# A change to a kernel

A Trainium2 kernel in raw Bass. Each change is traced through the code before it is run; then its result is given, and at the end why.

## The inputs

From the reference program:

~~~python
kernel_name = 'mk_gps_d2_gnn_r8_e6cf32'
~~~

The reference program's inputs, by name, type and shape:

~~~text
x: float32 [1250, 512]
src: int32 [41250]
dst: int32 [41250]
L0_gnn_Ws_self: float32 [3, 512, 512]
L0_gnn_Ws_neigh: float32 [3, 512, 512]
L0_gnn_bs: float32 [3, 512]
L0_mix_Wq: float32 [512, 512]
L0_mix_Wkv: float32 [1024, 512]
L0_ffn_ln_g: float32 [512]
L0_ffn_ln_b: float32 [512]
L0_ffn_Wq: float32 [512, 512]
L0_ffn_Wk: float32 [512, 512]
L0_ffn_Wv: float32 [512, 512]
L0_ffn_Wo: float32 [512, 512]
L0_ffn_qn_g: float32 [64]
L0_ffn_kn_g: float32 [64]
L0_ffn_gate_W: float32 [512, 8]
L0_ffn_gate_b: float32 [8]
L0_ffn_W1: float32 [8, 512, 256]
L0_ffn_b1: float32 [8, 256]
L0_ffn_W2: float32 [8, 256, 512]
L0_ffn_b2: float32 [8, 512]
L1_gnn_weight: float32 [512, 512]
L1_mix_W_in: float32 [512, 512]
L1_mix_b_in: float32 [512]
L1_mix_Wq: float32 [64, 32]
L1_mix_Wk: float32 [64, 32]
L1_mix_Wv: float32 [64, 64]
L1_mix_W_out: float32 [512, 512]
L1_mix_b_out: float32 [512]
L1_ffn_router_w: float32 [512, 8]
L1_ffn_w1: float32 [8, 512, 256]
L1_ffn_b1: float32 [8, 256]
L1_ffn_w2: float32 [8, 256, 512]
L1_ffn_b2: float32 [8, 512]
~~~

## The kernel

This version passes the check below. Parts that the changes do not touch are left out, as marked.

~~~python
from contextlib import ExitStack
import numpy as np
import concourse.bass as bass
from concourse import mybir
F32 = mybir.dt.float32
F32R = mybir.dt.float32r
BF16 = mybir.dt.bfloat16
I32 = mybir.dt.int32
I16 = mybir.dt.int16
ALU = mybir.AluOpType
ACT = mybir.ActivationFunctionType
AX = mybir.AxisListType
N = 1250
D = 512
P = 125
T = N // P
KC = D // 128
EDGES = 41250
# ... lines 19 to 29 stand in the diff
EPS = 1e-5
EXACT_COUNT = 4000.0
SPANS = (slice(0, 112), slice(112, P))
class Chip:
    def __init__(self, nc, ctx):
        def sb(name, shape, dt):
            return ctx.enter_context(nc.sbuf_tensor(name, shape, dt))
        self.nc = nc
        self.in_use = []
        self.named = 0
        self.x = sb("x", [128, T, D], F32)
        self.ident = sb("ident", [128, 128], F32)
        self.ones = sb("ones", [128, 128], F32)
        self.inv_n = sb("inv_n", [128, T], F32)
        self.out_n = sb("out_n", [128, T], F32)
        self.gain = sb("gain", [128, 16], F32)
        self.small = sb("small", [128, 512], F32)
        self.ident_r = sb("ident_r", [P, 126], F32R)
        self.eps = sb("eps", [128, 1], F32)
        self.many = sb("many", [1, 2], I32)
        self.ps = ctx.enter_context(nc.psum_tensor("ps", [128, 8, 512], F32))
    def semaphore(self, name):
        self.named += 1
        handle = self.nc.alloc_semaphore(name=f"{name}_{self.named}")
        self.in_use.append(handle)
        return handle
    def recycle(self):
        self.nc.clear_and_free_semaphores(self.in_use)
        self.nc.all_engine_barrier()
        self.in_use = []
class Edges:
    def __init__(self, nc, ctx):
        def sb(name, shape, dt):
            return ctx.enter_context(nc.sbuf_tensor(name, shape, dt))
        with ExitStack() as early:
            self.ends = early.enter_context(nc.sbuf_tensor("ends", [SUPERS, 2, SUB * P], I32))
            self.f = early.enter_context(nc.sbuf_tensor("codes", [SUPERS, 4, SUB * P], F32))
            self.marks = early.enter_context(nc.sbuf_tensor("marks", [SUPERS, 3, WINDOWS], F32))
# ... lines 68 to 82 stand in the diff
    code = dstf
    least, most, number, up, down = (m.few[0:SUPERS, SUB * k:SUB * k + SUB] for k in range(5))
    wbase = m.marks[:, 0, :].unsqueeze(1).to_broadcast([SUPERS, SUB, WINDOWS])
    meets, side = (m.meets[:, k] for k in range(2))
    marks = m.marks[:, 1:3, :].rearrange("p a w -> p (a w)")
    ends = m.few[0:2 * WINDOWS, 15:16]
    wide = lambda x: x.unsqueeze(2).to_broadcast([SUPERS, SUB, WINDOWS])
    last, first, rows, before, bases, ones = (m.line[:, k, :] for k in range(6))
    loaded_x, loaded_e, const, iota, step, turned, maxed = map(c.semaphore, (
        "loaded_x", "loaded_e", "const", "iota", "step", "turned", "maxed"))
    LOCAL, CODE = 2 + 2 + 1, 2 + 2 + 2
    MARKS = CODE + 2 + 10
    with nc.Block() as block:
        @block.sync
        def _(sp):
            sp.dma_start(m.ends[:, 0, :], src.rearrange("(s e) -> s e", s=SUPERS)).then_inc(loaded_e, 16)
            sp.dma_start(m.ends[:, 1, :], dst.rearrange("(s e) -> s e", s=SUPERS)).then_inc(loaded_e, 16)
            for rows in SPANS:
                sp.dma_start(c.x[rows], x.rearrange("(t p) d -> p t d", p=P)[rows]).then_inc(loaded_x, 16)
            sp.wait_ge(loaded_x, 32)
        @block.gpsimd
        def _(pool):
            nc.gpsimd.memset(c.ident[:], 0.0).then_inc(const, 1)
            nc.gpsimd.memset(c.ones[:], 1.0).then_inc(const, 1)
            nc.gpsimd.iota(m.marks[:, 0, :], [[W, WINDOWS]], base=0, channel_multiplier=0,
                           allow_small_or_imprecise_dtypes=True).then_inc(const, 1)
            nc.gpsimd.iota(number, [[1, SUB]], base=0, channel_multiplier=SUB,
                           allow_small_or_imprecise_dtypes=True).then_inc(const, 1)
            pool.wait_ge(const, 4)
            nc.gpsimd.affine_select(out=c.ident[:], in_=c.ident[:], compare_op=ALU.not_equal, fill=1.0, base=0,
# ... lines 113 to 121 stand in the diff
            v.wait_ge(loaded_e, 32)
            link(nc.vector.tensor_copy(srcf, m.ends[:, 0, :]))
            link(nc.vector.tensor_copy(dstf, m.ends[:, 1, :]))
            link(nc.vector.tensor_scalar(tile, srcf, 1.0 / P, -float(P // 2) / P, ALU.mult, ALU.add))
            link(nc.vector.tensor_scalar(tile, tile, float(3 * 2 ** 22), float(-3 * 2 ** 22), ALU.add, ALU.add))
            link(nc.vector.scalar_tensor_tensor(local, tile, float(-P), srcf, ALU.mult, ALU.add))
            link(nc.vector.scalar_tensor_tensor(code, dstf, float(T), tile, ALU.mult, ALU.add))
            chunks = code.rearrange("p (j e) -> p j e", j=SUB)
            link(nc.vector.tensor_reduce(most, chunks, AX.X, ALU.max))
            link(nc.vector.tensor_reduce(least, chunks, AX.X, ALU.min))
            v.wait_ge(const, 5)
            link(nc.vector.tensor_scalar(least, least, float(1 - W), None, ALU.add))
            link(nc.vector.tensor_scalar(up, number, 1.0, None, ALU.add))
            link(nc.vector.tensor_scalar(down, number, -1.0, float(CHUNKS), ALU.mult, ALU.add))
            link(nc.vector.tensor_tensor(meets, wbase, wide(most), ALU.is_le))
            link(nc.vector.tensor_tensor(side, wbase, wide(least), ALU.is_ge))
            link(nc.vector.tensor_tensor(meets, meets, side, ALU.mult))
            link(nc.vector.tensor_tensor(side, meets, wide(up), ALU.mult))
            link(nc.vector.tensor_reduce(marks[:, 0:WINDOWS], side.rearrange("p j w -> p w j"), AX.X, ALU.max))
            link(nc.vector.tensor_tensor(side, meets, wide(down), ALU.mult))
# ... lines 142 to 149 stand in the diff
            v.wait_ge(turned, 8)
            link(nc.vector.tensor_copy(m.line[:, 0:2, :].rearrange("p a w -> p (a w)"), c.ps[0:1, 7, 0:2 * WINDOWS]))
            link(nc.vector.tensor_scalar(last, last, 1.0, None, ALU.max))
            link(nc.vector.tensor_scalar(first, first, -1.0, float(CHUNKS), ALU.mult, ALU.add))
            link(nc.vector.scalar_tensor_tensor(first, last, -1.0, first, ALU.add, ALU.min))
# ... lines 155 to 167 stand in the diff
            for k in range(6):
                pe.wait_ge(step, LOCAL if k < 3 else CODE)
                of = (local if k < 3 else code).rearrange("p (j e) -> p j e", j=SUB)
                nc.tensor.transpose(c.ps[0:P, k, 0:SUPERS], of[:, k % 3, :], c.ident[0:SUPERS, 0:SUPERS]).then_inc(turned, 1)
            pe.wait_ge(step, MARKS)
# ... lines 173 to 210 stand in the diff
                    v.wait_ge(inverted, 1)
                    nc.vector.tensor_tensor(shift, minus_mean, inverse, ALU.mult).then_inc(inverted, 1)
        @block.tensor
# ... lines 214 to 256 stand in the diff
                    act.wait_ge(kept[w % 3], 32 * (w // 3))
# ... lines 258 to 263 stand in the diff
                        nc.scalar.activation(nat[0:P, t, :], c.x[0:P, t, :], ACT.Identity, scale=inverse[:, t:t + 1],
                                             bias=shift[:, t:t + 1])
        @block.sync
        def _(sp):
            for w in range(WINDOWS):
                sp.wait_ge(window_free, w + 1)
                for rows in SPANS:
                    sp.dma_start(c.adj[rows, :, w * (W // T):(w + 1) * (W // T)].bitcast(F32), m.counts[rows, w % 3]).then_inc(kept[w % 3], 16)
            for k in range(3):
                sp.wait_ge(kept[k], 32 * ((WINDOWS + 2 - k) // 3))
def load_all(block, loads, loaded):
    @block.sync
    def _(sp):
        for to, of in loads:
            sp.dma_start(to, of).then_inc(loaded, 16)
        if loads:
            sp.wait_ge(loaded, 16 * len(loads))
def moments_of(c):
    return (c.small[0:P, 60:80].rearrange("p (t s) -> p t s", t=T), c.small[0:P, 0:60].rearrange("p (t s) -> p t s", t=T))
# ... lines 283 to 286 left out
def stage_layernorm(c, nat, to, gains=None, loads=(), twice=False, taken=False):
# ... lines 288 to 292 left out
    with ExitStack() as s:
        stats_done, moments, shifted, rooted, inverted, loaded, normal, made, copied, low_done, scaled = map(c.semaphore, (
            "stats_done", "moments", "shifted", "rooted", "inverted", "loaded", "normal", "made", "copied", "low_done", "scaled"))
        block = s.enter_context(nc.Block())
        if loads:
            load_all(block, loads, loaded)
        @block.scalar
        def _(act):
            for k in range(2 if twice else 1):
                act.wait_ge(shifted, k + 1)
                nc.scalar.activation(root, root, ACT.Sqrt).then_inc(rooted, 1)
            if gains is not None:
                act.wait_ge(loaded, 16 * len(loads))
            for g, (t0, n, k) in enumerate(tiles):
                act.wait_ge(made, g + 1)
                here, ps = to[0][:, k, t0 * P:(t0 + n) * P], c.ps[:, g % 8, 0:n * P]
                if gains is None:
                    nc.scalar.activation(here, ps, ACT.Copy).then_inc(copied, 1)
                else:
                    nc.scalar.activation(here, ps, ACT.Identity, scale=gains[0][:, k:k + 1], bias=gains[1][:, k:k + 1]).then_inc(copied, 1)
        @block.tensor
        def _(pe):
            for g, (t0, n, k) in enumerate(tiles):
                pe.wait_ge(normal, t0 + n)
                if g >= 8:
                    pe.wait_ge(copied if len(to) == 1 else low_done, g - 7)
                for j in range(n):
                    ins = nc.tensor.transpose(c.ps[:, g % 8, j * P:(j + 1) * P], nat[0:P, t0 + j, 128 * k:128 * k + 128],
                                              c.ident[0:P, 0:P])
                ins.then_inc(made, 1)
        @block.vector
        def _(v):
            if not taken:
                for t in range(T):
                    nc.vector.bn_stats(stats[:, t, :], of[0:P, t, :]).then_inc(stats_done, 1)
                for t in range(T):
                    v.wait_ge(stats_done, t + 1)
                    nc.vector.bn_aggr(mv[:, t, :], stats[:, t, :]).then_inc(moments, 1)
                v.wait_ge(moments, T)
            nc.vector.tensor_scalar(root, mv[:, :, 1], EPS, None, ALU.add).then_inc(shifted, 1)
            v.wait_ge(rooted, 1)
            nc.vector.reciprocal(inverse, root).then_inc(inverted, 1)
            v.wait_ge(inverted, 1)
# ... lines 336 to 346 left out
            for t in range(T):
                nc.vector.tensor_scalar(nat[0:P, t, :], of[0:P, t, :], mv[:, t, 0:1], inverse[:, t:t + 1],
                                        ALU.subtract, ALU.mult).then_inc(normal, 1)
            if len(to) == 2:
                for g, (t0, n, k) in enumerate(tiles):
                    v.wait_ge(copied, g + 1)
                    cols = slice(t0 * P, (t0 + n) * P)
                    nc.vector.tensor_tensor(to[1][:, k, cols], c.ps[:, g % 8, 0:n * P], to[0][:, k, cols].bitcast(F32),
                                            ALU.subtract).then_inc(low_done, 1)
def column(ap, n=KC):
    return ap.rearrange("(k p) -> p k", k=n)
class Graph:
    def __init__(self, c, ctx):
        def sb(name, shape, dt=F32):
            return ctx.enter_context(c.nc.sbuf_tensor("graph_" + name, shape, dt))
# ... lines 362 to 368 left out
        self.sums = flat[0:P, 3820:3820 + N]
        self.scratch = flat[:, 3820:3820 + 2 * 418].rearrange("p (a n) -> p a n", a=2)
    def place_mix(self, nc, ctx):
        def sb(name, shape, dt=F32):
            return ctx.enter_context(nc.sbuf_tensor("graph_" + name, shape, dt))
# ... lines 374 to 380 left out
RING = 6
# ... lines 382 to 401 left out
MIX_SLOT = number_mix()
IN_MIX_SLOT = list(MIX_SLOT)
def stage_linear(c, g, weights, small):
    nc = c.nc
    groups = [(t0, n, k) for t0, n in QUERIES for k in range(KC)]
# ... lines 407 to 409 left out
    with ExitStack() as s:
        (loaded0, loaded1, loaded2, loaded3, loaded_small, cleared, turned, high, low, w_turned, w_high, w_low, made, least, exped,
         elu_out, v_made, v_out, kv_done, summed, degree_made, degree_out, most_done) = map(c.semaphore, (
             "loaded0", "loaded1", "loaded2", "loaded3", "loaded_small", "cleared", "turned", "high", "low", "w_turned", "w_high",
             "w_low", "made", "least", "exped", "elu_out", "v_made", "v_out", "kv_done", "summed", "degree_made", "degree_out",
             "most_done"))
        loaded = (loaded0, loaded1, loaded2)
        block = s.enter_context(nc.Block())
# ... lines 418 to 422 left out
        def _(sp):
            sp.dma_start(g.other[:], wq.rearrange("(m p) n -> p m n", p=128)).then_inc(loaded0, 16)
            sp.wait_ge(turned, 12)
            sp.dma_start(g.raw, wk.rearrange("(m p) n -> p m n", p=128)).then_inc(loaded1, 16)
            for to, of in small:
                sp.dma_start(to, of).then_inc(loaded_small, 16)
            sp.wait_ge(w_turned, 4)
            sp.dma_start(g.other[:], wv.rearrange("(m p) n -> p m n", p=128)).then_inc(loaded2, 16)
            sp.wait_ge(w_turned, 8)
            sp.dma_start(g.raw, neigh.rearrange("(k p) n -> p k n", p=128)).then_inc(loaded3, 16)
            sp.wait_ge(loaded3, 16)
            sp.wait_ge(loaded_small, 16 * len(small))
        @block.gpsimd
        def _(pool):
            nc.gpsimd.memset(g.kv[:], 0.0).then_inc(cleared, 1)
            nc.gpsimd.memset(g.vo[:, :, :, 128:132], 1.0).then_inc(cleared, 1)
        @block.tensor
        def _(pe):
            def wait_for_slot(kind, k):
                before = MIX_SLOT[kind, k] - RING
                if before < 0:
                    return
                kind, k = IN_MIX_SLOT[before]
                if kind == "turn":
                    pe.wait_ge(low, k + 1)
                elif kind == "w":
                    pe.wait_ge(w_low, k + 1)
                elif kind == "q":
                    pe.wait_ge(elu_out, k + 1)
                elif kind == "k":
                    pe.wait_ge(elu_out, 12 + k + 1)
                elif kind == "v":
                    pe.wait_ge(v_out, k + 1)
            def turn_weights(z):
                pe.wait_ge(loaded[z], 16)
# ... lines 458 to 473 left out
            for i, (t0, n, k) in enumerate(groups):
# ... lines 475 to 478 left out
                ins.then_inc(turned, 1)
            turn_weights(0)
            for j, (m, c0, n) in enumerate(SIDES_OF_Q):
                if j == 0:
                    pe.wait_ge(low, 12)
# ... lines 484 to 487 left out
                split_product(nc, c.ps[:, bank("q", j), 0:n],
                              [[g.w[:, 0, part, k, 128 * m:128 * m + 128] for part in range(2)] for k in range(KC)],
                              [[g.xt[:, part, k, c0:c0 + n] for part in range(2)] for k in range(KC)]).then_inc(made, 1)
            for t in range(T):
# ... lines 492 to 494 left out
                split_product(nc, c.ps[0:P, bank("k", t), :], tile,
                              [[g.w[:, 1, part, k, :] for part in range(2)] for k in range(KC)]).then_inc(made, 1)
# ... lines 497 to 505 left out
            for b, (c0, n) in enumerate(COLS):
                wait_for_slot("degree", b)
                nc.tensor.matmul(c.ps[:, bank("degree", b), 0:n], c.ones[0:P, :], g.sums[:, c0:c0 + n], start=True,
# ... lines 509 to 516 left out
        def _(act):
# ... lines 518 to 526 left out
            for i, (t0, n, k) in enumerate(groups):
                act.wait_ge(turned, i + 1)
                nc.scalar.activation(g.xt[:, 0, k, t0 * P:(t0 + n) * P], c.ps[:, bank("turn", i), 0:n * P], ACT.Copy).then_inc(high, 1)
# ... lines 530 to 535 left out
            for t in range(T):
# ... lines 537 to 542 left out
                nc.scalar.activation(g.vo[:, t % 2, :, 0:128], c.ps[0:P, bank("v", t), :].rearrange("p (a q) -> p a q", a=4),
                                     ACT.Copy, scale=1.0 / N).then_inc(v_out, 1)
# ... lines 545 to 552 left out
        def _(v):
            def take_weights_low(z):
                for k in range(KC):
                    i = KC * z + k
                    v.wait_ge(w_high, i + 1)
                    nc.vector.tensor_tensor(g.w[:, z % 2, 1, k, :], c.ps[:, bank("w", i), :], g.w[:, z % 2, 0, k, :].bitcast(F32),
                                            ALU.subtract).then_inc(w_low, 1)
            def take_least(i, ps):
                v.wait_ge(made, i + 1)
# ... lines 562 to 565 left out
            def finish_elu(i, ps, to):
                v.wait_ge(exped, i + 1)
                rows, n = ps.shape
                nc.vector.scalar_tensor_tensor(to, ps, 0.0, elu_tmp[0:rows, i % 2, 0:n], ALU.max, ALU.add).then_inc(elu_out, 1)
# ... lines 570 to 572 left out
            for i, (t0, n, k) in enumerate(groups):
                v.wait_ge(high, i + 1)
                cols = slice(t0 * P, (t0 + n) * P)
                nc.vector.tensor_tensor(g.xt[:, 1, k, cols], c.ps[:, bank("turn", i), 0:n * P], g.xt[:, 0, k, cols].bitcast(F32),
                                        ALU.subtract).then_inc(low, 1)
# ... lines 578 to 586 left out
            v.wait_ge(turned, 12)
# ... lines 588 to 616 left out
def stage_linear_quotients(c, g, turned_counts):
# ... lines 618 to 625 left out
    with ExitStack() as s:
        made, step, quotient, added, split_high, split_low, turned, evicted, placed0, placed1, placed2, placed3 = map(c.semaphore, (
            "made", "step", "quotient", "added", "split_high", "split_low", "turned", "evicted", "placed0", "placed1", "placed2", "placed3"))
        placed = (placed0, placed1, placed2, placed3)
        block = s.enter_context(nc.Block())
        @block.sync
        def _(sp):
            for g_, (i, t0, n) in enumerate(tiles):
                sp.wait_ge(evicted, g_ + 1)
                for rows in SPANS:
                    sp.dma_start(turned_counts[rows, i, t0 * P:(t0 + n) * P], staged[rows, g_ % 4, 0:n * P]).then_inc(placed[g_ % 4], 16)
            for k in range(4):
                sp.wait_ge(placed[k], 32 * uses[k])
        @block.tensor
        def _(pe):
            def turn(g_):
# ... lines 642 to 647 left out
                ins.then_inc(turned, 1)
            for t in range(T):
# ... lines 650 to 654 left out
                ins.then_inc(made, 1)
# ... lines 656 to 658 left out
        def _(act):
            nc.scalar.activation(g.w[:, 0, 0], g.raw, ACT.Copy).then_inc(split_high, 1)
            for g_, (i, t0, n) in enumerate(tiles):
                act.wait_ge(turned, g_ + 1)
                if g_ >= 4:
                    act.wait_ge(placed[g_ % 4], 32 * (g_ // 4))
                nc.scalar.activation(staged[:, g_ % 4, 0:n * P], c.ps[0:P, 6 + g_ % 2, 0:n * P], ACT.Copy).then_inc(evicted, 1)
        @block.vector
        def _(v):
            link = chain(v, step)
            for t in range(T):
                v.wait_ge(made, t + 1)
                ps, (low, inverse) = banks[t % PAIRS_OF_BANKS], r[t % 2]
                link(nc.vector.tensor_scalar(low, ps[:, :, :, 128:130], 1e-6, 1.0 / N, ALU.add, ALU.mult))
                link(nc.vector.reciprocal(inverse, low))
                if t >= 4:
                    v.wait_ge(added, t - 3)
                for h in range(2):
                    ins = nc.vector.tensor_tensor(g.tmp[0:P, t % 4, 256 * h:256 * h + 256].rearrange("p (a b d) -> p a b d", a=2, b=2),
                                                  ps[:, h, :, 0:128].rearrange("p a (b d) -> p a b d", b=2),
                                                  inverse[:, h].unsqueeze(3).to_broadcast([P, 2, 2, 64]), ALU.mult)
                ins.then_inc(quotient, 1)
        @block.gpsimd
        def _(pool):
            pool.wait_ge(split_high, 1)
            nc.gpsimd.tensor_tensor(g.w[:, 0, 1], g.raw, g.w[:, 0, 0].bitcast(F32), ALU.subtract).then_inc(split_low, 1)
            for t in range(T):
                pool.wait_ge(quotient, t + 1)
                x = c.x[0:P, t, :]
                nc.gpsimd.tensor_tensor(x, x, g.tmp[0:P, t % 4, :], ALU.add).then_inc(added, 1)
def counted_sum(nc, ps, counts, parts, flip, exact, before=()):
    as_type = (lambda ap: ap.bitcast(F32)) if exact else (lambda ap: ap)
    pairs = list(before) + [(counts[t], part[t]) for t in range(T) for part in parts]
    for k, (count, part) in enumerate(pairs):
        l, r = (part, count) if flip else (count, part)
        ins = nc.tensor.matmul(ps, as_type(l), as_type(r), start=(k == 0), stop=(k == len(pairs) - 1))
# ... lines 695 to 701 left out
def stage_graph(c, g, u, weights, biases, b_all):
# ... lines 703 to 705 left out
    with ExitStack() as s:
        (loaded_w, loaded_b, split_high, split_low, u_made, u_high, u_low, own_made, made, mult, added, positive, high, low, degrees,
         inverted, taken, step, out) = map(c.semaphore, (
             "loaded_w", "loaded_b", "split_high", "split_low", "u_made", "u_high", "u_low", "own_made", "made", "mult", "added",
             "positive", "high", "low", "degrees", "inverted", "taken", "step", "out"))
        block = s.enter_context(nc.Block())
        @block.sync
        def _(sp):
            for i, w in enumerate(weights):
                if i:
                    sp.wait_ge(split_low, i)
                sp.dma_start(g.raw, w.rearrange("(k p) n -> p k n", p=128)).then_inc(loaded_w, 16)
            sp.dma_start(g.b_all, b_all.partition_broadcast(P)).then_inc(loaded_b, 16)
            sp.wait_ge(loaded_w, 16 * len(weights))
            sp.wait_ge(loaded_b, 16)
        @block.tensor
        def _(pe):
            def neighbours(layer):
                if layer:
                    pe.wait_ge(split_low, 2 * layer)
                for t in range(T):
                    if layer:
                        chunk = (t * P + P - 1 - 2) // 416
                        pe.wait_ge(low, 12 * (layer - 1) + KC * (chunk + 1))
# ... lines 730 to 747 left out
            def aggregate(layer, chunk, exact):
                c0, n = COLS[chunk]
                pe.wait_ge(u_low, T * (layer + 1))
                for m in range(KC):
                    if chunk:
                        pe.wait_ge(mult, 12 * layer + KC * (chunk - 1) + m + 1)
                    counted_sum(nc, c.ps[:, m, 0:n], [c.adj[0:P, t, c0:c0 + n] for t in range(T)],
                                [[u[0:P, part, t, 128 * m:128 * m + 128] for t in range(T)] for part in range(2)], True,
                                exact).then_inc(made, 1)
            def natural(tile, exact):
# ... lines 758 to 764 left out
                split_product(nc, c.ps[0:P, 2 * (tile % 4) + 1, :],
                              [[g.xt[:, part, k, tile * P:tile * P + P] for part in range(2)] for k in range(KC)],
                              [[g.w[:, 1, part, k, :] for part in range(2)] for k in range(KC)]).then_inc(made, 1)
# ... lines 768 to 778 left out
        def _(pool):
            def weights_low(i):
                pool.wait_ge(split_high, i + 1)
                slot = (i + 1) % 2
                nc.gpsimd.tensor_tensor(g.w[:, slot, 1], g.raw, g.w[:, slot, 0].bitcast(F32), ALU.subtract).then_inc(split_low, 1)
            weights_low(0)
            for layer in range(LAYERS - 1):
                weights_low(2 * layer + 1)
                for i in range(12):
# ... lines 788 to 791 left out
                    nc.gpsimd.tensor_copy(g.xt[:, 0, m, c0:c0 + n], g.scratch[:, i % 2, 0:n]).then_inc(high, 1)
# ... lines 793 to 871 left out
def chain(engine, sem):
    count = [0]
    def link(ins):
        count[0] += 1
        ins.then_inc(sem, 1)
        engine.wait_ge(sem, count[0])
# ... lines 878 to 881 left out
FRONT_DENSE, SPARSE, BACK_DENSE = (0, 1), (2, 3, 4, 5, 6), (7,)
# ... lines 883 to 894 left out
QUERIES = [(0, 4), (4, 4), (8, 2)]
# ... lines 896 to 903 left out
SETS = 3
# ... lines 905 to 920 left out
SLOT = number_slots()
IN_SLOT = list(SLOT)
SLOTS = len(SLOT)
class Attention:
    def __init__(self, c, outer, ctx):
        def sb(name, shape, dt=F32):
            return ctx.enter_context(c.nc.sbuf_tensor("attention_" + name, shape, dt))
# ... lines 928 to 940 left out
        self.sums = c.small[0:P, 112:272].rearrange("p (i h) -> p i h", h=HEADS)
        self.roots = c.small[0:P, 272:432].rearrange("p (i h) -> p i h", h=HEADS)
        self.qgain, self.kgain, self.gain = (c.gain[:, k:k + 1] for k in (8, 9, 10))
    def place_projection(self, nc, ctx):
        def sb(name, shape, dt=F32):
            return ctx.enter_context(nc.sbuf_tensor("attention_" + name, shape, dt))
# ... lines 947 to 951 left out
        def sb(name, shape, dt=F32):
            return ctx.enter_context(nc.sbuf_tensor("attention_" + name, shape, dt))
# ... lines 954 to 958 left out
def stage_project(c, m, g, b, gain_loads, weights, kept):
    nc = c.nc
    mv, _ = moments_of(c)
    root, inverse, second = (c.small[0:P, a:a + 10] for a in (80, 90, 100))
    groups = [(t0, n, k) for t0, n in QUERIES for k in range(KC)]
    G = len(groups)
    with ExitStack() as s:
# ... lines 966 to 970 left out
        block = s.enter_context(nc.Block())
# ... lines 972 to 974 left out
        def _(sp):
            for z, w in enumerate(weights):
                if z:
                    sp.wait_ge(split_low, z)
                sp.dma_start(m.raw[:], w.rearrange("(k p) n -> p k n", p=128)).then_inc(loaded_w, 16)
                if z == 0:
                    for to, of in gain_loads:
                        sp.dma_start(to, of).then_inc(loaded_gains, 16)
                    for span in SPANS:
                        sp.dma_start(kept[span], c.x[span]).then_inc(stored, 16)
            sp.wait_ge(loaded_w, 48)
            sp.wait_ge(stored, 32)
# ... lines 987 to 1032 left out
        def _(act):
# ... lines 1034 to 1047 left out
            for i, (t0, n, k) in enumerate(groups):
# ... lines 1049 to 1051 left out
                nc.scalar.activation(m.passing[:, i % 2, 0:n * P], c.ps[:, i % 8, 0:n * P], ACT.Identity, scale=g[:, k:k + 1],
                                     bias=b[:, k:k + 1]).then_inc(passed, 1)
# ... lines 1054 to 1108 left out
def stage_heads(c, m, wo, turned_counts, sorted_rows, totals):
    nc = c.nc
    with ExitStack() as s:
# ... lines 1112 to 1116 left out
        block = s.enter_context(nc.Block())
# ... lines 1118 to 1150 left out
        def _(pool):
# ... lines 1152 to 1177 left out
            for h in range(HEADS):
                if h == 2:
                    pool.wait_ge(emptied, 16 * (len(SPARSE) + 1))
                    nc.gpsimd.iota(m.empty[:, :, D].bitcast(I32), [[128, NOBODY // 128]], base=N + NOBODY,
                                   channel_multiplier=1).then_inc(blank, 1)
# ... lines 1183 to 1194 left out
        def _(pe):
            def wait_for_slot(h, kind, k):
                before = SLOTS * (h // 2) + SLOT[kind, h % 2 == 0, k] - 3
# ... lines 1198 to 1286 left out
        def _(act):
            def take_high(p, j):
# ... lines 1289 to 1292 left out
                for h in (2 * p, 2 * p + 1):
                    to, ps = m.ops[0:64, h % SETS, z, columns(q)], c.ps[rows(h), bank("side", 0, j), 0:QUERIES[q][1] * P]
# ... lines 1295 to 1309 left out
            def take(h, q):
# ... lines 1311 to 1315 left out
                mine, ones = rows(h), rows(h + 1)
# ... lines 1317 to 1394 left out
        def sb(part, shape, dt=F32):
            return ctx.enter_context(c.nc.sbuf_tensor(f"{name}_{part}", shape, dt))
# ... lines 1397 to 1410 left out
        def sb(part, shape, dt=F32):
            return ctx.enter_context(nc.sbuf_tensor(f"{name}_{part}", shape, dt))
# ... lines 1413 to 1419 left out
def split_product(nc, ps, left, right):
    pairs = [(l[i], r[j]) for l, r in zip(left, right) for i, j in ((0, 0), (0, 1), (1, 0))]
    for k, (l, r) in enumerate(pairs):
        ins = nc.tensor.matmul(ps, l, r, start=(k == 0), stop=(k == len(pairs) - 1))
# ... lines 1424 to 1427 left out
def stage_experts(c, m, w1_d, w2_d, b2_d, reload):
# ... lines 1429 to 1433 left out
    wide = lambda x: x.unsqueeze(2).to_broadcast(s8)
    turns = [(c.ps[0:8, k, 0:n * P], slice(t0 * P, (t0 + n) * P)) for k, (t0, n) in enumerate(QUERIES)]
    with ExitStack() as s:
# ... lines 1437 to 1442 left out
        loaded = (loaded0, loaded1)
        aggregated = c.semaphore("aggregated")
        block = s.enter_context(nc.Block())
# ... lines 1446 to 1448 left out
        def _(sp):
            sp.dma_start(m.b2, b2_d).then_inc(loaded_b, 16)
            for to, of in reload:
                sp.dma_start(to, of).then_inc(loaded_x, 16)
            for e in range(2, EXPERTS):
                sp.wait_ge(split_low, 2 * (e - 1))
                for to, of in m.loads(e, w1_d, w2_d):
                    sp.dma_start(to, of).then_inc(loaded[e % 2], 16)
            sp.wait_ge(loaded_b, 16)
            sp.wait_ge(loaded_x, 16 * len(reload))
            for par in range(2):
                sp.wait_ge(loaded[par], 32 * (EXPERTS // 2 - 1))
        @block.gpsimd
        def _(pool):
            for e in range(EXPERTS):
                par = e % 2
                for k, half in enumerate(halves):
                    pool.wait_ge(split_high, 2 * e + k + 1)
                    nc.gpsimd.tensor_tensor(m.split[:, par, 1, half], m.raw[:, par, half], m.split[:, par, 0, half].bitcast(F32),
                                            ALU.subtract).then_inc(split_low, 1)
                if e == 0:
                    nc.gpsimd.memset(m.biases_k[:].bitcast(F32), 0.0).then_inc(zeroed, 1)
                    nc.gpsimd.memset(m.weights_k[:].bitcast(F32), 0.0).then_inc(zeroed, 1)
# ... lines 1472 to 1529 left out
        def _(act):
# ... lines 1531 to 1544 left out
            for e in range(EXPERTS):
                for q, (f, c0, n) in enumerate(HID_TILES):
# ... lines 1547 to 1550 left out
                    nc.scalar.activation(gelu, c.ps[:, q % 3, 0:n], ACT.Gelu_apprx_tanh,
                                         bias=m.b1[:, 2 * e + f:2 * e + f + 1]).then_inc(gelued, 1)
# ... lines 1553 to 1565 left out
        def _(v):
# ... lines 1567 to 1582 left out
            moments = chain(v, aggregated)
# ... lines 1584 to 1622 left out
def split_tiles_on_tensor(c, tiles, loads=()):
    nc = c.nc
    with ExitStack() as s:
        made, high_done, low_done, loaded = map(c.semaphore, ("made", "high_done", "low_done", "loaded"))
        block = s.enter_context(nc.Block())
        load_all(block, loads, loaded)
        @block.tensor
        def _(pe):
            for g, (rows, cols, make, _, _) in enumerate(tiles):
                if g >= 8:
                    pe.wait_ge(low_done, g - 7)
                make(c.ps[0:rows, g % 8, 0:cols]).then_inc(made, 1)
        @block.scalar
        def _(act):
            for g, (rows, cols, _, high, _) in enumerate(tiles):
                act.wait_ge(made, g + 1)
                nc.scalar.activation(high, c.ps[0:rows, g % 8, 0:cols], ACT.Copy).then_inc(high_done, 1)
        @block.vector
        def _(v):
            for g, (rows, cols, _, high, low) in enumerate(tiles):
                v.wait_ge(high_done, g + 1)
                nc.vector.tensor_tensor(low, c.ps[0:rows, g % 8, 0:cols], high.bitcast(F32), ALU.subtract).then_inc(low_done, 1)
# ... lines 1645 to 1691 left out
ROUTED_SLOT, HID_BEFORE, DENSE_BEFORE = number_routed()
# ... lines 1693 to 1695 left out
        def sb(within, part, shape, dt=F32):
            return within.enter_context(c.nc.sbuf_tensor("routed_" + part, shape, dt))
        with ExitStack() as early:
            self.rows = sb(early, "rows", [P, T, ROW])
# ... lines 1700 to 1707 left out
def stage_routed_experts(c, m, h, w1_d, w2_d, b2_d, sorted_rows, totals, store):
# ... lines 1709 to 1713 left out
    wide = lambda x: x.unsqueeze(2).to_broadcast(s8)
    turns = [(c.ps[0:8, k, 0:n * P], slice(t0 * P, (t0 + n) * P)) for k, (t0, n) in enumerate(QUERIES)]
    last = BACK_DENSE[-1]
    with ExitStack() as s:
# ... lines 1718 to 1725 left out
        loaded = [[c.semaphore(f"loaded{par}{k}") for k in range(2)] for par in range(2)]
        split_high, split_low = ([c.semaphore(f"split_{part}{k}") for k in range(2)] for part in ("high", "low"))
        reloaded = [c.semaphore(f"reloaded{k}") for k in range(len(RELOADS))]
        block = s.enter_context(nc.Block())
        f = m.work[:, 0:20 * 80].rearrange("p (a t e) -> p a t e", a=20, t=T)
        expert, left, same, key, one, two, both, slots, keep, spare, start, place = (f[:, k] for k in range(12))
# ... lines 1732 to 1750 left out
        def _(sp):
            def load_weights(e, k):
                sp.wait_ge(split_low[k], e - 1)
                to, of = m.loads(e, w1_d, w2_d)[k]
# ... lines 1755 to 1848 left out
        def _(pe):
            def wait_for_slot(kind, k):
                before = ROUTED_SLOT[kind, k] - 5
# ... lines 1852 to 1855 left out
            def count():
# ... lines 1857 to 1956 left out
        def _(act):
# ... lines 1958 to 1973 left out
            def take_hidden(e, first=0, last=len(HID_TILES)):
                for q, (f, c0, n) in hidden_tiles(e)[first:last]:
# ... lines 1976 to 1980 left out
                    nc.scalar.activation(gelu, c.ps[:, at % 3, 0:n], ACT.Gelu_apprx_tanh,
                                         bias=m.b1[:, 2 * e + f:2 * e + f + 1]).then_inc(gelued, 1)
# ... lines 1983 to 2022 left out
        def _(v):
            link = chain(v, step)
            def first(of, top, i, hot):
# ... lines 2026 to 2162 left out
        def sb(within, name, shape, dt=F32):
            return within.enter_context(c.nc.sbuf_tensor("layer1_" + name, shape, dt))
# ... lines 2165 to 2197 left out
    for kind, count in (("turn", len(GROUPS)), ("in", len(IN_TILES)), ("u", T), ("key", len(KEY_TILES)), ("pair", len(PAIR_TILES))):
# ... lines 2199 to 2215 left out
def stage_layer1(c, m, a):
    nc = c.nc
    mv, _ = moments_of(c)
# ... lines 2219 to 2222 left out
    wide = lambda ap: ap.unsqueeze(2).to_broadcast([P, 80, 32])
    scale = c.out_n[0:P, :]
    with ExitStack() as s:
# ... lines 2226 to 2234 left out
        block = s.enter_context(nc.Block())
# ... lines 2236 to 2260 left out
        def _(pool):
            nc.gpsimd.memset(m.wk[:], 0.0).then_inc(cleared, 1)
            nc.gpsimd.memset(m.wqv[:], 0.0).then_inc(cleared, 1)
            for z in range(2):
                pool.wait_ge(split_high, z + 1)
                nc.gpsimd.tensor_tensor(m.w[:, z, 1], m.raw[:, z], m.w[:, z, 0].bitcast(F32), ALU.subtract).then_inc(split_low, 1)
            pool.wait_ge(loaded_b, 16)
            for t in range(T):
                pool.wait_ge(normal, t + 1)
                x = c.x[0:P, t, :]
                nc.gpsimd.tensor_tensor(x, x, m.b_out[:], ALU.add).then_inc(biased, 1)
            pool.wait_ge(pair_made, len(PAIR_TILES))
            nc.gpsimd.memset(m.kv[:], 0.0).then_inc(cleared, 1)
        @block.tensor
        def _(pe):
            def wait_for_slot(kind, k):
                before = L1_SLOT[kind, k] - L1_RING
# ... lines 2278 to 2460 left out
        def _(v):
            link, moments = chain(v, query_step), chain(v, aggregated)
# ... lines 2463 to 2601 left out
~~~

## The check

Each version is built for the chip and then run in the instruction-level simulator with its race detector on. The run must end, and the outputs must be finite and agree with the reference within bounds. A version can fail by a data race, a semaphore race, a deadlock, NaN or inf, wrong values, a read of memory that it has not written, or a refusal by the build. The simulator fills memory that was never written with NaN and refuses most reads of bytes that still belong to an earlier tile.

## Change 1, to the kernel above

~~~diff
--- before.py
+++ after.py
@@ -19,11 +19,13 @@
 SUPERS = 110
 SUB = 3
 CHUNKS = SUPERS * SUB
-STRIDE = 16
+STRIDE = 15
+PART = 5
 PAD = STRIDE - 1
-SPARE = STRIDE
-FRONT = 50
-SHARE = 5
+FRONT = 234
+FRONT_PART = 26
+SHARE = 4
+WIDE = P + 1
 W = 500
 WINDOWS = N * T // W
 COLS = [(0, 418), (418, 416), (834, 416)]
@@ -68,15 +70,17 @@
             self.meets = early.enter_context(nc.sbuf_tensor("meets", [SUPERS, 2, SUB, WINDOWS], F32))
             self.line = early.enter_context(nc.sbuf_tensor("line", [1, 6, WINDOWS], F32))
         self.code_hot = sb("code_hot", [P, STRIDE, W], BF16)
-        self.gcol = sb("gcol", [P, CHUNKS + PAD + SPARE], F32)
-        self.lcol = sb("lcol", [P, CHUNKS + PAD + SPARE], F32)
-        self.iota = sb("iota", [P, W], I16)
-        self.local_hot = sb("local_hot", [P, CHUNKS + PAD + SPARE, P], BF16)
+        self.gpair = sb("gpair", [P, CHUNKS + PAD, 2], I16)
+        self.lpair = sb("lpair", [P, CHUNKS, 2], I16)
+        self.lcol = sb("lcol", [P, CHUNKS], F32)
+        self.near = sb("near", [P, WIDE], I16)
+        self.wide = sb("wide", [P, 3, W], I16)
+        self.local_hot = sb("local_hot", [P, CHUNKS + PAD, WIDE], BF16)
         self.counts = sb("counts", [P, 3, T, W // T], F32)
-        self.square = sb("square", [P, 2, P], F32)
+        self.square = sb("square", [P, 2, SHARE, P], BF16)
         self.zeros = sb("zeros", [P, P], BF16)
         self.few = sb("few", [128, 18], F32)
-        self.bounds = sb("bounds", [1, 2, WINDOWS], I32)
+        self.bounds = sb("bounds", [1, WINDOWS], I32)
 def stage_codes(c, m, x, src, dst):
     nc = c.nc
     srcf, dstf, tile, local = (m.f[:, k, :] for k in range(4))
@@ -113,9 +117,14 @@
                                     pattern=[[-1, 128]], channel_multiplier=1).then_inc(const, 1)
             nc.gpsimd.memset(m.zeros[:], 0.0).then_inc(iota, 1)
             nc.gpsimd.memset(c.eps[:], EPS).then_inc(iota, 1)
-            nc.gpsimd.iota(m.iota[:], [[1, W]], base=0, channel_multiplier=0).then_inc(iota, 1)
-            nc.gpsimd.memset(m.gcol[:, CHUNKS:], -1.0).then_inc(iota, 1)
-            nc.gpsimd.memset(m.lcol[:, CHUNKS:], -1.0).then_inc(iota, 1)
+            nc.gpsimd.iota(m.near[:], [[1, WIDE]], base=0, channel_multiplier=0).then_inc(iota, 1)
+            nc.gpsimd.memset(m.gpair[:, CHUNKS:, :], -1).then_inc(iota, 1)
+            nc.gpsimd.memset(m.local_hot[:, CHUNKS:, :], 0.0).then_inc(iota, 1)
+        @block.scalar
+        def _(act):
+            for k in range(3):
+                act.wait_ge(turned, k + 1)
+                nc.scalar.activation(m.lcol[:].rearrange("p (s j) -> p s j", j=SUB)[:, :, k], c.ps[0:P, k, 0:SUPERS], ACT.Copy)
         @block.vector
         def _(v):
             link = chain(v, step)
@@ -142,8 +151,8 @@
             link(nc.vector.tensor_reduce(marks[:, WINDOWS:], side.rearrange("p j w -> p w j"), AX.X, ALU.max))
             v.wait_ge(turned, 6)
             for k in range(6):
-                to = (m.lcol if k < 3 else m.gcol)[:, 0:CHUNKS].rearrange("p (s j) -> p s j", j=SUB)
-                link(nc.vector.tensor_copy(to[:, :, k % 3], c.ps[0:P, k, 0:SUPERS]))
+                to = (m.lpair if k < 3 else m.gpair)[:, 0:CHUNKS, :].rearrange("p (s j) x -> p s j x", j=SUB)
+                link(nc.vector.tensor_copy(to[:, :, k % 3, :], c.ps[0:P, k, 0:SUPERS].unsqueeze(2).to_broadcast([P, SUPERS, 2])))
             v.wait_ge(turned, 7)
             nc.vector.tensor_reduce(ends, c.ps[0:2 * WINDOWS, 6, 0:SUPERS], AX.X, ALU.max).then_inc(maxed, 1)
             link(nc.vector.memset(ones, 1.0))
@@ -155,13 +164,13 @@
             link(nc.vector.tensor_tensor(rows, last, first, ALU.subtract))
             link(nc.vector.tensor_scalar(rows, rows, (STRIDE - 1) / 2, 1.0 / STRIDE, ALU.add, ALU.mult))
             link(nc.vector.tensor_scalar(rows, rows, float(2 ** 23), float(-2 ** 23), ALU.add, ALU.add))
+            low, high = (m.bounds[:].bitcast(I16).rearrange("p (w h) -> p w h", h=2)[:, :, k] for k in range(2))
+            link(nc.vector.scalar_tensor_tensor(low, first, 32.0, rows, ALU.mult, ALU.add))
             link(nc.vector.tensor_scalar(rows, rows, float(STRIDE), None, ALU.mult))
-            link(nc.vector.tensor_tensor(last, first, rows, ALU.add))
             link(nc.vector.tensor_tensor_scan(before, ones, rows, 0.0, ALU.mult, ALU.add))
-            link(nc.vector.tensor_tensor(before, before, last, ALU.subtract))
-            link(nc.vector.tensor_scalar(m.bounds[:, 1, :], before, float(CHUNKS), None, ALU.add))
-            link(nc.vector.scalar_tensor_tensor(bases, first, 512.0, last, ALU.mult, ALU.add))
-            link(nc.vector.tensor_copy(m.bounds[:, 0, :], bases))
+            link(nc.vector.tensor_tensor(before, before, rows, ALU.subtract))
+            link(nc.vector.tensor_tensor(before, before, first, ALU.subtract))
+            link(nc.vector.tensor_scalar(high, before, float(CHUNKS), None, ALU.add))
         @block.tensor
         def _(pe):
             pe.wait_ge(const, 5)
@@ -173,38 +182,50 @@
             nc.tensor.transpose(c.ps[0:2 * WINDOWS, 6, 0:SUPERS], marks, c.ident[0:SUPERS, 0:SUPERS]).then_inc(turned, 1)
             pe.wait_ge(maxed, 1)
             nc.tensor.transpose(c.ps[0:1, 7, 0:2 * WINDOWS], ends, c.ident[0:2 * WINDOWS, 0:2 * WINDOWS]).then_inc(turned, 1)
-NORMAL_AT = 12
+NORMAL_AT = 15
 def stage_adjacency(c, m, nat):
     nc = c.nc
     minus_mean, squares, inverse, shift = (c.small[0:P, k:k + T] for k in range(0, 4 * T, T))
-    hot, used, window_done, window_free, fronted, local_pool, local_act, squared, kept0, kept1, kept2, moments, inverted = map(c.semaphore, (
-        "hot", "used", "window_done", "window_free", "fronted", "local_pool", "local_act", "squared", "kept0", "kept1", "kept2", "moments", "inverted"))
+    hot, used, window_done, window_free, fronted, numbered, local_act, squared, kept0, kept1, kept2, moments, inverted = map(c.semaphore, (
+        "hot", "used", "window_done", "window_free", "fronted", "numbered", "local_act", "squared", "kept0", "kept1", "kept2", "moments", "inverted"))
     kept = (kept0, kept1, kept2)
-    def bounds(engine, w):
-        both = engine.value_load(m.bounds[0:1, 0, w:w + 1], min_val=0, max_val=512 * CHUNKS - 1)
-        made = engine.value_load(m.bounds[0:1, 1, w:w + 1], min_val=0, max_val=(CHUNKS + PAD) * (WINDOWS + 1))
-        return (engine.snap(both >> 9).with_bounds(min_val=0, max_val=CHUNKS - 1), engine.snap(both & 511).with_bounds(min_val=1, max_val=CHUNKS + PAD), made)
+    def load_bounds(engine):
+        return [engine.value_load(m.bounds[0:1, w:w + 1], min_val=32 << 5, max_val=2 ** 31 - 1) for w in range(WINDOWS)]
+    def bounds(engine, both):
+        first = engine.snap((both >> 5) & 511).with_bounds(min_val=0, max_val=CHUNKS - 1)
+        passes = engine.snap(both & 31)
+        end = engine.snap(first + passes * STRIDE).with_bounds(min_val=1, max_val=CHUNKS + PAD)
+        return first, end, engine.snap(both >> 16).with_bounds(min_val=1, max_val=(CHUNKS + PAD) * (WINDOWS + 1))
+    def pairs(ap, count, width):
+        return ap.rearrange("p (c x) -> p c x", x=2).unsqueeze(1).to_broadcast([P, count, width // 2, 2])
     with nc.Block() as block:
         @block.gpsimd
         def _(pool):
-            for k in range(FRONT, CHUNKS + PAD):
-                if k % SHARE:
-                    nc.gpsimd.tensor_scalar(m.local_hot[:, k, :], m.iota[:, 0:P], m.lcol[:, k:k + 1], None,
-                                            ALU.is_equal).then_inc(local_pool, 2 if k % SHARE == 1 else 1)
+            for w in range(WINDOWS):
+                if w >= 3:
+                    pool.wait_ge(window_done, w - 2)
+                nc.gpsimd.iota(m.wide[:, w % 3, :], [[1, W]], base=W * w, channel_multiplier=0).then_inc(numbered, 1)
         @block.vector
         def _(v):
-            for k in range(0, FRONT, FRONT // 2):
-                to = m.local_hot[:, k:k + FRONT // 2, :]
-                nc.vector.tensor_tensor(to, m.iota[:, 0:P].unsqueeze(1).to_broadcast([P, FRONT // 2, P]),
-                                        m.lcol[:, k:k + FRONT // 2].unsqueeze(2).to_broadcast([P, FRONT // 2, P]),
+            for k in range(0, FRONT, FRONT_PART):
+                to = m.local_hot[:, k:k + FRONT_PART, :].rearrange("p n (c x) -> p n c x", x=2)
+                nc.vector.tensor_tensor(to, pairs(m.near[:], FRONT_PART, WIDE),
+                                        m.lpair[:, k:k + FRONT_PART, :].unsqueeze(2).to_broadcast([P, FRONT_PART, WIDE // 2, 2]),
                                         ALU.is_equal).then_inc(fronted, 1)
+            loaded = load_bounds(v)
             for w in range(WINDOWS):
-                first, end, made = bounds(v, w)
-                with v.Fori(first, end, STRIDE) as r:
-                    for j in range(STRIDE):
-                        v.wait_ge(used, made + r + (j + 1))
-                        nc.vector.tensor_scalar(m.code_hot[:, j, :], m.iota[:], m.gcol[:, bass.ds(r + j, 1)],
-                                                float(-W * w), ALU.subtract, ALU.is_equal).then_inc(hot, 1)
+                first, end, made = bounds(v, loaded[w])
+                v.wait_ge(numbered, w + 1)
+                def codes(r):
+                    for k in range(0, STRIDE, PART):
+                        v.wait_ge(used, made + r + (k + PART))
+                        to = m.code_hot[:, k:k + PART, :].rearrange("p n (c x) -> p n c x", x=2)
+                        nc.vector.tensor_tensor(to, pairs(m.wide[:, w % 3, :], PART, W),
+                                                m.gpair[:, bass.ds(r + k, PART), :].unsqueeze(2).to_broadcast([P, PART, W // 2, 2]),
+                                                ALU.is_equal).then_inc(hot, PART)
+                codes(first)
+                with v.Fori(first + STRIDE, end, STRIDE) as r:
+                    codes(v.snap(r).with_bounds(min_val=STRIDE, max_val=CHUNKS - 1))
                 if w == NORMAL_AT:
                     v.wait_ge(moments, 2 * T + 2)
                     nc.vector.reciprocal(inverse, squares).then_inc(inverted, 1)
@@ -214,43 +235,48 @@
         def _(pe):
             pe.sem_inc(used, STRIDE + CHUNKS)
             pe.sem_inc(hot, CHUNKS)
-            pe.sem_inc(local_pool, FRONT)
             pe.sem_inc(local_act, FRONT)
-            pe.wait_ge(fronted, 2)
+            loaded = load_bounds(pe)
+            pe.wait_ge(fronted, FRONT // FRONT_PART)
             for w in range(WINDOWS):
-                first, end, made = bounds(pe, w)
+                first, end, made = bounds(pe, loaded[w])
                 if w >= 8:
                     pe.wait_ge(window_free, w - 7)
-                for local in (local_pool, local_act):
-                    pe.wait_ge(local, end)
+                pe.wait_ge(local_act, end)
                 out = c.ps[0:P, w % 8, 0:W]
-                nc.tensor.matmul(out, m.zeros[:], m.local_hot[:, 0:W // P, :], start=True, stop=False)
-                with pe.Fori(first, end, STRIDE) as r:
-                    for j in range(STRIDE):
-                        pe.wait_ge(hot, made + r + (j + 1))
-                        nc.tensor.matmul(out, m.local_hot[:, bass.ds(r + j, 1), :], m.code_hot[:, j, :], start=False,
-                                         stop=False).then_inc(used, 1)
-                nc.tensor.matmul(out, m.zeros[:], m.local_hot[:, 0:W // P, :], start=False,
-                                 stop=True).then_inc(window_done, 1)
+                def products(r, opens):
+                    for k in range(0, STRIDE, PART):
+                        pe.wait_ge(hot, made + r + (k + PART))
+                        for j in range(k, k + PART):
+                            ins = nc.tensor.matmul(out, m.local_hot[:, bass.ds(r + j, 1), 0:P], m.code_hot[:, j, :],
+                                                   start=(opens and j == 0), stop=False)
+                        ins.then_inc(used, PART)
+                products(first, True)
+                with pe.Fori(first + STRIDE, end, STRIDE) as r:
+                    products(pe.snap(r).with_bounds(min_val=STRIDE, max_val=CHUNKS - 1), False)
+                nc.tensor.matmul(out[:, 0:2], m.zeros[:], m.local_hot[:, 0, 0:2], start=False, stop=True).then_inc(window_done, 1)
         @block.scalar
         def _(act):
-            for i, k in enumerate(range(FRONT, CHUNKS + PAD, SHARE)):
-                square = m.square[:, i % 2, :]
+            groups = list(range(FRONT, CHUNKS, SHARE))
+            for i, k in enumerate(groups):
+                square = m.square[:, i % 2]
                 if i >= 2:
                     act.wait_ge(local_act, FRONT + SHARE * (i - 1))
-                nc.scalar.activation(square, m.iota[:, 0:P], ACT.Square, scale=-1.0, bias=m.lcol[:, k:k + 1]).then_inc(squared, 1)
-                act.wait_ge(squared, i + 1)
-                nc.scalar.activation(m.local_hot[:, k, :], square, ACT.Relu, scale=-1.0,
-                                     bias=c.ones[0:P, 0:1]).then_inc(local_act, SHARE)
-            for t in range(T):
+                for j in range(SHARE):
+                    nc.scalar.activation(square[:, j, :], m.near[:, 0:P], ACT.Square, scale=-1.0, bias=m.lcol[:, k + j:k + j + 1]).then_inc(squared, 1)
+                act.wait_ge(squared, SHARE * (i + 1))
+                nc.scalar.activation(m.local_hot[:, k:k + SHARE, 0:P], square, ACT.Relu, scale=-1.0,
+                                     bias=c.ones[0:P, 0:1]).then_inc(local_act, SHARE + (PAD if i == len(groups) - 1 else 0))
+            def sums(t):
                 nc.scalar.activation(nat[0:P, t, :], c.x[0:P, t, :], ACT.Copy, scale=-1.0 / D,
                                      accum_out=minus_mean[:, t:t + 1]).then_inc(moments, 1)
-            act.wait_ge(moments, T)
-            for t in range(T):
+            def deviations(t):
+                act.wait_ge(moments, T)
                 nc.scalar.activation(nat[0:P, t, :], c.x[0:P, t, :], ACT.Square, bias=minus_mean[:, t:t + 1],
                                      accum_out=squares[:, t:t + 1]).then_inc(moments, 1)
-            act.wait_ge(moments, 2 * T)
-            nc.scalar.activation(squares, squares, ACT.Sqrt, scale=1.0 / D, bias=c.eps[0:P, :]).then_inc(moments, 2)
+            def roots():
+                act.wait_ge(moments, 2 * T)
+                nc.scalar.activation(squares, squares, ACT.Sqrt, scale=1.0 / D, bias=c.eps[0:P, :]).then_inc(moments, 2)
             for w in range(WINDOWS):
                 act.wait_ge(window_done, w + 1)
                 if w >= 3:
@@ -258,6 +284,14 @@
                 nc.scalar.activation(m.counts[:, w % 3],
                                      c.ps[0:P, w % 8, 0:W].rearrange("p (d t) -> p t d", t=T),
                                      ACT.Copy).then_inc(window_free, 1)
+                if w < T // 2:
+                    sums(2 * w)
+                    sums(2 * w + 1)
+                elif w < T:
+                    deviations(2 * w - T)
+                    deviations(2 * w + 1 - T)
+                elif w == T:
+                    roots()
                 if w == NORMAL_AT:
                     act.wait_ge(inverted, 2)
                     for t in range(T):
~~~

### Trace

1. The diff, in order.
 - Constants: `STRIDE` 16→15, `PART = 5`, `PAD` 14, `FRONT` 234, `FRONT_PART` 26, `SHARE` 4, `WIDE` 126. `SPARE` goes.
 - `Edges`: `gcol` becomes I16 `gpair`; `lpair`, `near`, `wide` are new; `local_hot` is [P,344,126], `square` BF16, `bounds` [1,25] I32.
 - `stage_codes`, Pool: three setup instructions are replaced. Scalar: a new block copies banks 0–2 to `lcol`.
 - `stage_codes`, Vector: paired I16 copies, and a packed `bounds`.
 - `stage_adjacency`: `local_pool` goes, `numbered` arrives. Pool makes `wide`; Vector builds five codes per instruction; the first pass is peeled; PE opens with the first product; ACT spreads the moments. `NORMAL_AT` becomes 15.

2. Space and overlay. Before: 16000+2·1440+1000+90000+1000+200 = 111080 bytes. After: 15000+1376+1320+1320+252+3000+86688+2000+100 = 111056. The early buffers take 3000+6000+300+600+600 = 10500 bytes, inside the 15000 of `code_hot`, which comes first. So `gpair`, `lpair`, `lcol` and the `local_hot` padding, written while the codes live, lie beyond them.

3. Initial bytes. The `iota` semaphore had five increments and has five now. `gpair[:, 330:344]` is -1 and `local_hot[:, 330:344]` is 0, both by Pool. Chunks 0..233 come from nine 26-chunk instructions. Chunks 234..329 come from 24 ACT groups of four. ACT leaves column 125 unwritten; does anything read it? The products use `0:P`, and the closing matmul uses `m.local_hot[:, 0, 0:2]`, which Vector wrote. No unwritten read follows.

4. `lcol` on ACT: `act.wait_ge(turned, k + 1)` precedes each read of bank k. No increment follows, but the reader is the next Block's ACT, across the Block boundary. Can Vector read the same bank at that moment? It waits `turned` 6 and reads banks 0–5, and nothing orders it after ACT. The Trainium skill on PSUM counts simultaneous reads by two engines on one bank and quadrant as a collision, so the gap is real. ACT can start at `turned` 1, 2, 3, whose transposes need only `LOCAL` and `const` 5. Vector, after its own `const` 5 wait, issues a chain of at least nine linked operations before these copies, while ACT has three 110-column copies. An overlap needs ACT to be late (an activation table load could add to this). It involves no write, so no bytes are contended. It remains a possible, not a certain, fault.

5. Packed bounds. For n = last-first, passes = round((n+7)/15): n=1 gives 0.53→1, n=15 gives 1.47→1, n=16 gives 1.53→2, n=330 gives 22.47→22. That is the ceiling, below 32. `low` = 32·first+passes, at most 32·329+22 = 10550, within I16. It is linked before `rows` is multiplied by 15. `high` = exclusive sum - first + 330: at least 1, at most under 8944. The old value was inclusive sum - (first+rows) + 330, the same number. The word is at least 65537, above `min_val` 1024. `>>5 & 511`, `& 31` and `>>16` recover the three fields.

6. Passes. `end` = first+15·passes ≤ 344. The largest r is 329, and `bass.ds(r + k, PART)` ends at 329+10+5 = 344, inside `gpair`. With one pass `Fori(first+15, end)` is empty on both engines; the loop has a computed start and end, and the printed lines do not show its test, so a pre-tested loop is assumed. 25 loaded words stay live per engine; no printed line gives a register limit.

7. Ring of codes. `used` starts at 345. Window 0, first pass: `made+first` = 330, and Vector waits 335, 340, 345, all met. The next pass waits 350, met when PE's first group adds 5; that group's last matmul carries the increment, and the skill's TensorE page says matmuls complete in program order. `hot` starts at 330; PE waits 335 and Vector has added 5. The next window starts at exclusive sum + 330, so counts continue. The last window is the same arithmetic. No slot is rewritten early.

8. `local_act`: PE adds 234. ACT at i=2 waits 238, group 0 finished; at i=23 it waits 322, group 21 finished, the same `square` slot. `squared` reaches 4(i+1). The final 4+14 brings 344, covering any `end`. ACT's increments alone total 110, so every wait above 234 still needs PE's share, as the threshold intends. BF16 rounding of a square of at least 1 still gives Relu(1-square)=0, and zero stays zero.

9. `wide`: Pool at w=3 waits `window_done` 1; PE finished window 0 only after `hot` from Vector's last read, so slot 0 is free. Vector waits `numbered` w+1. The last base is 12000, and values reach 12499, within I16. Codes 10·dst+tile match. -1 never matches.

10. Operands. The new comparisons are [P,5,250,2] and [P,26,63,2]: three free dimensions, in SBUF, I16 in and BF16 out, all starting at partition 0. The scalar-operand page's `s3s3d3_tt` has three 3-D patterns, and `stage_linear_quotients` uses the same rank. Integers this small compare exactly in fp32.

11. PSUM. The first product has `start=(opens and j == 0)` with all 500 columns, so it clears the bank's bits and overwrites; k=5 and 10 use j≥5, never a second start. The end matmul covers two columns with `stop=True`. Are the other 498 left open? The PSUM page says that on hardware `last_mm` has no observable effect, and a synchronised mid-group read is allowed there. `window_done` rides on the last matmul, so all sums have landed.

12. ACT schedule. Windows 0–4 run sums 0..9; 5–9 run deviations 0..9 after `moments` 10; window 10 waits 20 and adds 2. Vector at w=15 waits 22, available after window 10. ACT at 15 waits `inverted` 2, after `window_done` 16, whose codes Vector already issued. PE at window 16 needs `window_free` 9. Nothing circular. `nat` rewrites are separated by those `moments` waits.

13. Weighing. No certain fault emerges. The riskiest new access is ACT's read of banks 0–2 beside Vector's; it is not ordered by a semaphore, but both are reads, and Vector's chain stands in front of its own. After it come the empty `Fori` and the live registers, which the printed lines do not settle. The new code ring closes on `v.wait_ge(used, made + r + (k + PART))`. The forecast is a pass, with a bank conflict as the main alternative.

Verdict before the run: it passes the check (chance of passing: 72 in 100).

### Result

The version failed with a data race.

~~~text
PsumBankConflict: PSUM bank conflict (core 0): DVE READ(ps) and the earlier Activation READ(ps) both use PSUM bank 0, partitions 0-31, and nothing orders them: the earlier instruction is Activation instruction #1 and engine DVE is only synchronized with Activation instructions through #0.
Prior Instruction I-75 : ACT Activation wait:S[turned_6]>=1 out=[dt.float32@lcol_set:[[330, 125], [3, 110]]] in=[dt.float32@ps_set:[[4096, 125], [1, 110]], 0, 1, 0] func=ActivationFunctionType.Copy 
Current Instruction I-121 : DVE TensorCopy wait:S[turned_6]>=6 out=[dt.int16@lpair_set:[[660, 125], [6, 110], [1, 2]]] in=[dt.float32@ps_set:[[4096, 125], [1, 110], [0, 2]]]  update:S[step_5]++1
~~~

## Trying a fix

Step 4 found this: the earlier Activation read I-75 fills `lcol` from bank 0; DVE I-121 copies that bank to `lpair`, knowing only `turned` 6. ACT's three copies must signal completion, and Vector must wait before its first bank, covering banks 0, 1 and 2.

~~~diff
--- before.py
+++ after.py
@@ -93,6 +93,6 @@
     wide = lambda x: x.unsqueeze(2).to_broadcast([SUPERS, SUB, WINDOWS])
     last, first, rows, before, bases, ones = (m.line[:, k, :] for k in range(6))
-    loaded_x, loaded_e, const, iota, step, turned, maxed = map(c.semaphore, (
-        "loaded_x", "loaded_e", "const", "iota", "step", "turned", "maxed"))
+    loaded_x, loaded_e, const, iota, step, turned, maxed, copied = map(c.semaphore, (
+        "loaded_x", "loaded_e", "const", "iota", "step", "turned", "maxed", "copied"))
     LOCAL, CODE = 2 + 2 + 1, 2 + 2 + 2
     MARKS = CODE + 2 + 10
@@ -125,5 +125,5 @@
             for k in range(3):
                 act.wait_ge(turned, k + 1)
-                nc.scalar.activation(m.lcol[:].rearrange("p (s j) -> p s j", j=SUB)[:, :, k], c.ps[0:P, k, 0:SUPERS], ACT.Copy)
+                nc.scalar.activation(m.lcol[:].rearrange("p (s j) -> p s j", j=SUB)[:, :, k], c.ps[0:P, k, 0:SUPERS], ACT.Copy).then_inc(copied, 1)
         @block.vector
         def _(v):
@@ -151,4 +151,5 @@
             link(nc.vector.tensor_reduce(marks[:, WINDOWS:], side.rearrange("p j w -> p w j"), AX.X, ALU.max))
             v.wait_ge(turned, 6)
+            v.wait_ge(copied, 3)
             for k in range(6):
                 to = (m.lpair if k < 3 else m.gpair)[:, 0:CHUNKS, :].rearrange("p (s j) x -> p s j x", j=SUB)
~~~

Three completed ACT copies bring `copied` to 3 before Vector reads any bank, so all three shared banks are ordered. ACT needs only `turned` 1 to 3, which do not depend on this wait, so no cycle forms, and the `step` thresholds stay unchanged. One more semaphore is a small risk. The later adjacency stage may still hide a fault, such as the two-column closing matmul or the peeled loops; a pass remains likelier. Chance of passing: 83 in 100.

The patched version failed with a data race.

~~~text
RaceCondition: Single-core race (core 0)
WRITE(code_hot) without proper synchronization with prior op READ(code_hot) which is PE instruction #24, but this WRITE is only synchronized with PE instructions through #23.
Prior Instruction I-3246 :  PE Matmult out=[dt.float32@ps_set:[[4096, 125], [1, 500]]] in=[dt.bfloat16@code_hot_set:[[7500, 125], [1, 500]], dt.bfloat16@local_hot_set:R[PE_tmp_3244][[43344, 125], [1, 125]]] start_tensor_calc=False stop_tensor_calc=False tile_size=(128, 128) tile_position=(0, 0) 
Current Instruction I-592 : DVE TensorTensor out=[dt.bfloat16@code_hot_set:[[7500, 125], [1, 2500]]] in=[dt.int16@wide_set+500:[[1500, 125], [0, 5], [1, 500]], dt.int16@gpair_set:R[DVE_tmp_597][[688, 125], [2, 5], [0, 250], [1, 2]]] op=AluOpType.is_equal  update:S[hot_9]+=5
~~~

### A second try, on top of the first

The PSUM conflict is gone; a fault it hid now shows. DVE I-592, window 1's first code group (`wide` offset 500), can overwrite `code_hot` before PE #24, I-3246, has read it. Counting eight transposes and window 0's fifteen first-pass products ends at #23, so #24, reading slot 0 without `start`, is the `Fori` body. Two packed passes would make I-592 wait `used` 330+30+5 = 365, covering #24 to #28. One pass makes it wait 350, while the extra body's last wait, 360, reaches exactly #23. Thus the empty `Fori(first + STRIDE, end, STRIDE)` evidently ran once, against step 6's assumption. The peel set this off. Each loop must again begin at `first`, since passes is at least 1; PE then needs a static opening matmul.

~~~diff
--- before.py
+++ after.py
@@ -225,7 +225,6 @@
                                                 m.gpair[:, bass.ds(r + k, PART), :].unsqueeze(2).to_broadcast([P, PART, W // 2, 2]),
                                                 ALU.is_equal).then_inc(hot, PART)
-                codes(first)
-                with v.Fori(first + STRIDE, end, STRIDE) as r:
-                    codes(v.snap(r).with_bounds(min_val=STRIDE, max_val=CHUNKS - 1))
+                with v.Fori(first, end, STRIDE) as r:
+                    codes(v.snap(r).with_bounds(min_val=0, max_val=CHUNKS - 1))
                 if w == NORMAL_AT:
                     v.wait_ge(moments, 2 * T + 2)
@@ -246,14 +245,14 @@
                 pe.wait_ge(local_act, end)
                 out = c.ps[0:P, w % 8, 0:W]
-                def products(r, opens):
+                def products(r):
                     for k in range(0, STRIDE, PART):
                         pe.wait_ge(hot, made + r + (k + PART))
                         for j in range(k, k + PART):
                             ins = nc.tensor.matmul(out, m.local_hot[:, bass.ds(r + j, 1), 0:P], m.code_hot[:, j, :],
-                                                   start=(opens and j == 0), stop=False)
+                                                   start=False, stop=False)
                         ins.then_inc(used, PART)
-                products(first, True)
-                with pe.Fori(first + STRIDE, end, STRIDE) as r:
-                    products(pe.snap(r).with_bounds(min_val=STRIDE, max_val=CHUNKS - 1), False)
+                nc.tensor.matmul(out, m.zeros[:], m.local_hot[:, 0:W // P, 0:P], start=True, stop=False)
+                with pe.Fori(first, end, STRIDE) as r:
+                    products(pe.snap(r).with_bounds(min_val=0, max_val=CHUNKS - 1))
                 nc.tensor.matmul(out[:, 0:2], m.zeros[:], m.local_hot[:, 0, 0:2], start=False, stop=True).then_inc(window_done, 1)
         @block.scalar
~~~

Both loops now run exactly the packed number of passes, so `used` and `hot` advance as `made` predicts. The opening matmul writes zeros over 4·125 = 500 columns from chunks already covered by `fronted`; slicing to `P` keeps the shape despite rows of 126. It touches neither code slot nor count, and products accumulate afterwards. The strided moving operand and later stages' unseen faults are the remaining risks; a pass is likely. Chance of passing: 86 in 100.

The patched version passed the check.

The run confirms that both patches together clear the check; the first was run alone only up to the second race, and the patched version was not run on a chip. Both faults are cured. Given up are the peeled pass, PE's opening with a product, and overlap between ACT's copies and Vector's. "Each loop must again begin at `first`" is too strong: a guard skipping the empty loop would also serve.

## Why change 1 failed

The deciding rule stands in the message and on the Trainium skill's PSUM page: two engines on one bank and quadrant at once collide, reads against reads included. Before the change Vector alone copied banks 0 to 5.

On a chip the overlap depends on timing: Vector runs a chain of linked operations before its copies, so ACT is likely finished. Where they do meet, the page records `PSUM_COLLISION` and mostly wrong data for colliding readers. Not run on a chip.

The second run showed another fault. A ring's wait protects a slot only while the counts that it assumes match the passes that run. `made` counts the packed passes, so a loop body beyond them puts `used` and `hot` ahead of the counts that every later threshold assumes. The runs bear out that `Fori` with a computed start and end runs its body once when its range is empty. Before the change this could not matter: the loop began at `first`, and each window has at least one pass.

The trace in hindsight. Step 4 found the exact pair, wrote "nothing orders it after ACT", then discounted it with "no bytes are contended" and an estimate of which engine arrives first. Neither ground clears the pair: the PSUM page it cited counts reads against reads, and a check with a race detector asks for a semaphore path, not for likely timing. Step 13 then ranked it only as "the main alternative".

Step 4's "at least nine linked operations" after the `const` 5 wait holds: `MARKS = CODE + 2 + 10` gives 18 links before the copies, and ten of them follow that wait.

Step 2 miscounts the space before the change. `CHUNKS + PAD + SPARE` was 330 + 15 + 16 = 361, so `gcol` and `lcol` took 1444 bytes each and `local_hot` 90250, and the total was 111338, not 111080. The total after the change, 111056, is right, and the slip has no part in either fault.

Step 6 said that no printed line shows the loop's test, yet it went on with "a pre-tested loop is assumed". The second run bears against that assumption. Step 6's own bound of 329 on r rested on it too: with one pass the extra body runs at `first + STRIDE`, which is above 329 when `first` is above 314, and its last slice then ends beyond 344. Step 7's "No slot is rewritten early" rested on it and is false for the peeled loops, and so is step 13's statement that the ring closes. The first race had hidden this, and the patched version passes with both loops starting at `first`.

To carry over. When a change gives a second engine any access, even a read, to a PSUM bank and quadrant that another engine uses, look for a semaphore path or a barrier between the two accesses; a shared wait on the producer and a likely time gap do not order them against each other. When a change peels a loop's first pass, ask also what the loop does when no pass is left.
